# A change to a kernel

A Trainium2 kernel in raw Bass. Each change is traced through the code before it is run; then its result is given, and at the end why.

## The inputs

From the reference program:

~~~python
kernel_name = 'mk_gnn_resnorm_d2_gnn_r8_a1c2d4'
~~~

The reference program's inputs, by name, type and shape:

~~~text
x: float32 [6250, 128]
src: int32 [106250]
dst: int32 [106250]
edge_attr_128: float32 [106250, 128]
L0_gnn_W: float32 [256, 384]
L0_gnn_b: float32 [256]
L0_gnn_gamma: float32 [256]
L0_gnn_beta: float32 [256]
L1_gnn_W1: float32 [128, 64]
L1_gnn_b1: float32 [64]
L1_gnn_W2: float32 [64, 128]
L1_gnn_b2: float32 [128]
L1_gnn_gamma: float32 [128]
L1_gnn_beta: float32 [128]
~~~

## The kernel

This version passes the check below. Parts that the changes do not touch are left out, as marked.

~~~python
from contextlib import ExitStack
import concourse.bass as bass
from concourse import mybir
ALU = mybir.AluOpType
ACT = mybir.ActivationFunctionType
AX_X = mybir.AxisListType.X
F32 = mybir.dt.float32
BF16 = mybir.dt.bfloat16
I32 = mybir.dt.int32
I16 = mybir.dt.int16
F16 = mybir.dt.float16
PE_ENGINE = mybir.EngineType.PE
DVE_ENGINE = mybir.EngineType.DVE
P = 128
N_NODES, N_EDGES, H = 6250, 106250, 128
Z = 2 * H
BLOCKS = -(-N_NODES // P)
ROWS = BLOCKS * P
LAST = N_NODES - (BLOCKS - 1) * P
T_IN = N_EDGES // P
TAIL = N_EDGES - P * T_IN
T_ALL = T_IN + 1
G_IN = 10
N_GROUPS_IN = T_IN // G_IN
G = 8
SLOTS = -(-((N_EDGES + BLOCKS * (P - 1)) // P) // (2 * G)) * (2 * G)
N_GROUPS = SLOTS // G
HALF = SLOTS // 2
REC = H + 2
BN_EPS = 1e-5
LN_EPS = 1e-5
ALPHA = 0.2
INVALID = 127 * P
def wait(eng, semaphore, value):
    if not isinstance(value, int) or value > 0:
        eng.wait_ge(semaphore, value)
def settle(eng, turns):
    eng.sem_inc(turns, 1)
def groups(eng, front, back, n, slots, lag=1):
    def turn(g, s, use):
        if not isinstance(g, int) or g < n:
            front(g, s, use)
        if back is not None and not (isinstance(g, int) and g < lag):
            back(g - lag, (s - lag) % slots, use if s >= lag else use - 1)
    for g in range(2 * slots):
        turn(g, g % slots, g // slots + 1)
    with eng.Fori(2, n // slots) as it:
        for s in range(slots):
            turn(slots * it + s, s, it + 1)
    if back is not None:
        for g in range(n, n + lag):
            turn(g, g % slots, g // slots + 1)
def build(nc, x, src, dst, edge, W, bias, gamma0, beta0, W1, b1, W2, b2, gamma1, beta1, out):
    ctx = ExitStack()
    with ctx:
        def sb(name, shape, dt):
# ... lines 57 to 68 stand in the diff
        ones = sb("ones", [P, P], F32)
        tri = sb("tri", [P, P], F32)
        iota1 = sb("iota1", [P, P], F32)
        iota1b = sb("iota1b", [P, P], BF16)
        iota1h = sb("iota1h", [P, P], F16)
        iota_t = sb("iota_t", [P, SLOTS], F16)
        row0 = sb("row0", [P, P], F32)
        blk_row = sb("blk_row", [1, 2, P * 7], I32)
        srcloc = sb("srcloc", [P, SLOTS], F32)
        l1_loc = sb("l1_loc", [P, SLOTS], F32)
        l1_idx = sb("l1_idx", [P, SLOTS], I32)
        weT = sb("weT", [P, Z], F32)
        stat = sb("stat", [P, 16], F32)
        bn_s = stat[:, 0:2]
        bn_t = stat[:, 2:4]
        ARENA = 39000
        arena = sb("arena", [P, ARENA], F32)
        cursor = [0]
        def fresh(at=0):
            cursor[0] = at
        def tmp(shape, dt):
            n = 1
            for s in shape:
                n *= s
            words = n if dt in (F32, I32) else -(-n // 2)
            v = arena[:, cursor[0]:cursor[0] + words]
            cursor[0] += words
            assert cursor[0] <= ARENA, cursor[0]
            if dt != F32:
                v = v.bitcast(dt)
                if dt in (BF16, I16, F16):
                    v = v[:, 0:n]
            if len(shape) == 2:
                v = v.rearrange("p (a b) -> p a b", a=shape[0])
            elif len(shape) == 3:
                v = v.rearrange("p (a b c) -> p a b c", a=shape[0], b=shape[1])
            return v
        psum = ctx.enter_context(nc.psum_tensor("psum", [P, 8, 512], F32))
        def bank(i):
            return psum[:, i, :]
        src_i = tmp([T_ALL], I32)
        dst_i = tmp([T_ALL], I32)
        loc1 = tmp([T_ALL], F32)
        row_i = tmp([T_ALL], I32)
        lane_f = tmp([T_ALL], F32)
        tile_f = tmp([T_ALL], F32)
        v_a = tmp([T_ALL], F32)
        v_b = tmp([T_ALL], F32)
# ... lines 117 to 123 stand in the diff
                work[n] for n in ("tiles", "tend", "tstart", "tcmp", "blkf", "blki", "tnum"))
            def vector(dve):
                def after(ins):
                    after.n += 1
                    ins.then_inc(s["chain"], 1)
                    dve.wait_ge(s["chain"], after.n)
                after.n = 0
                for b in range(BLOCKS):
                    if b >= 4:
                        dve.wait_ge(s["counted"], b - 3)
                    if scalar_counts:
                        nc.vector.tensor_scalar(h_ring[:, b % 4, :], hi, float(b), None, ALU.is_equal).then_inc(s["hot"], 1)
                    else:
                        nc.vector.tensor_scalar(h_ring[:, b % 4, :], hi, float(b), None, ALU.is_equal, ALU.add,
                                                accum_out=cnt[:, b:b + 1]).then_inc(s["counted"], 1)
                dve.wait_ge(s["tot"], 1)
                total, before = bank(7)[:, 0:BLOCKS], bank(7)[:, 64:64 + BLOCKS]
                after(nc.vector.tensor_scalar(tnum, total, 127.0, None, ALU.add))
                after(nc.vector.tensor_scalar(tnum, tnum, 7, None, ALU.logical_shift_right))
                after(nc.vector.tensor_copy(tiles, tnum))
                after(nc.vector.tensor_tensor_scan(tend, tiles, tiles, 0.0, ALU.add, ALU.bypass))
# ... lines 145 to 150 stand in the diff
                dve.wait_ge(s["chain"], after.n)
                after(nc.vector.tensor_reduce(blkf, tcmp, op=ALU.add, axis=AX_X))
                after(nc.vector.tensor_scalar(blkf, blkf, float(BLOCKS - 1), None, ALU.min))
                nc.vector.tensor_copy(blki, blkf).then_inc(s["blk"], 1)
                nc.vector.memset(pos, 0.0).then_inc(s["pick"], 1)
                for b in range(BLOCKS):
                    if b >= 4:
                        dve.wait_ge(s["pick"], b - 2)
                    nc.vector.tensor_scalar(h_ring[:, b % 4, :], hi, float(b), None, ALU.is_equal).then_inc(s["hot2"], 1)
                    scan = psum[:, 2 * (b % 2):2 * (b % 2) + 2, :].rearrange("p a b -> p (a b)")[:, 0:T_ALL]
                    dve.wait_ge(s["hot2"], b + 1)
                    if b >= 2:
                        dve.wait_ge(s["pick"], b)
                    nc.vector.tensor_tensor_scan(scan, h_ring[:, b % 4, :], h_ring[:, b % 4, :], offs[:, b:b + 1],
                                                 ALU.add, ALU.bypass).then_inc(s["scan"], 1)
                    dve.wait_ge(s["scan"], b + 1)
                    dve.wait_ge(s["pick"], b + 1)
                    nc.vector.copy_predicated(pos, h_ring[:, b % 4, :].bitcast(I16), scan).then_inc(s["pick"], 1)
                dve.wait_ge(s["pick"], BLOCKS + 1)
            def scalar(act):
                for b in range(BLOCKS):
# ... lines 172 to 174 left out
                    nc.scalar.activation(work["junk"][:, b % 2, :], h_ring[:, b % 4, :], ACT.Copy,
                                         accum_out=cnt[:, b:b + 1]).then_inc(s["counted"], 1)
            def tensor(pe):
                pe.wait_ge(s["counted"], BLOCKS)
                nc.tensor.matmul(bank(7)[:, 0:BLOCKS], ones[:], cnt, start=True, stop=True)
                nc.tensor.matmul(bank(7)[:, 64:64 + BLOCKS], tri[:], cnt, start=True, stop=True).then_inc(s["tot"], 1)
# ... lines 181 to 187 left out
        def place_work(junk):
            w = dict(tiles=tmp([BLOCKS], F32), tend=tmp([BLOCKS], F32), tstart=tmp([BLOCKS], F32),
                     tcmp=tmp([7, BLOCKS], F32), blkf=tmp([7], F32), blki=tmp([7], I32), tnum=tmp([BLOCKS], I32),
                     tile_id=tmp([7], F32))
            if junk:
                w["junk"] = tmp([2, T_ALL], BF16)
            return w
        fresh(EARLY)
        w_sb = tmp([2, 3 * H], F32)
        wabT = tmp([2 * Z], F32)
        bias_bc = tmp([Z], F32)
        xT = tmp([2, P], F32)
        a_f = tmp([4, Z], F32)
        b_f = tmp([4, Z], F32)
        hi = tmp([T_ALL], F32)
        hi_i = tmp([T_ALL], I32)
        pos = tmp([T_ALL], F32)
        pos_i = tmp([T_ALL], I32)
        h_ring = tmp([4, T_ALL + 1], BF16)[:, :, 0:T_ALL]
# ... lines 207 to 225 stand in the diff
                sp.wait_ge(s_ci, 3)
                for ids, col in ((src, src_i), (dst, dst_i)):
                    sp.dma_start(col[:, 0:T_IN], ids[0:P * T_IN].rearrange("(p t) -> p t", p=P)).then_inc(s_load, 16)
                    sp.dma_start(col[0:TAIL, T_IN:T_ALL], ids[P * T_IN:N_EDGES].rearrange("(p t) -> p t", t=1)).then_inc(s_load, 16)
                sp.dma_start(w_sb, W.rearrange("(h p) k -> p h k", p=P)).then_inc(s_w, 16)
# ... lines 231 to 242 stand in the diff
                nc.gpsimd.memset(dst_i[:, T_IN:T_ALL], INVALID).then_inc(s_ci, 1)
                nc.gpsimd.memset(x_sb[:, BLOCKS - 1, :], 0.0).then_inc(s_ci, 1)
                nc.gpsimd.memset(zeros, 0.0).then_inc(s_zero, 1)
# ... lines 246 to 266 stand in the diff
                        nc.gpsimd.tensor_tensor(a, a, aparts[:, b, 0, :], ALU.subtract).then_inc(s_r1, 1)
                    if b >= 1:
# ... lines 269 to 274 stand in the diff
                act.wait_ge(s_wt, 1)
                nc.scalar.activation(wabT, bank(4), ACT.Copy).then_inc(s_we, 1)
                nc.scalar.activation(weT[:], bank(5)[:, 0:Z], ACT.Copy).then_inc(s_we, 1)
                def xt(b):
                    act.wait_ge(s_xt, b + 1)
                    if b >= 2:
                        act.wait_ge(s_ab, b - 1)
                    nc.scalar.activation(xT[:, b % 2, :], bank(6)[:, 0:P], ACT.Copy).then_inc(s_xe, 1)
                xt(0)
                for b in range(BLOCKS + 1):
                    if b + 1 < BLOCKS:
                        xt(b + 1)
                    if b < BLOCKS:
                        act.wait_ge(s_ab, b + 1)
                        nc.scalar.activation(aparts[:, b, 0, :], bank(4 + b % 2)[:, 0:Z], ACT.Copy).then_inc(s_ac, 1)
                        if b >= 4:
                            act.wait_ge(s_sp, b - 3)
                            act.wait_ge(s_bst[b % 4], 16 * (b // 4))
# ... lines 293 to 302 left out
            def _(dve):
                n = [0]
                def after(ins):
                    n[0] += 1
                    ins.then_inc(s_kc, 1)
                    dve.wait_ge(s_kc, n[0])
                dve.wait_ge(s_load, 64)
                after(nc.vector.tensor_scalar(hi_i, src_i, 7, None, ALU.logical_shift_right))
                after(nc.vector.tensor_copy(hi, hi_i))
                after(nc.vector.tensor_scalar(pos_i, src_i, P - 1, None, ALU.bitwise_and))
                dve.wait_ge(s_const, N_CONST)
                pv(dve)
                after(nc.vector.tensor_scalar(loc1, pos_i, 1.0, None, ALU.add))
                after(nc.vector.tensor_copy(pos_i, pos))
                after(nc.vector.tensor_scalar(hi_i, pos_i, P - 1, None, ALU.bitwise_and))
                after(nc.vector.tensor_scalar(pos_i, pos_i, 7, None, ALU.logical_shift_right))
                after(nc.vector.tensor_copy(hi, pos_i))
                after(nc.vector.scalar_tensor_tensor(pos, hi_i, float(SLOTS), hi, ALU.mult, ALU.add))
                after(nc.vector.tensor_copy(row_i, pos))
            @block.tensor
            def _(pe):
                pe.wait_ge(s_w, 32)
                pe.wait_ge(s_const, N_CONST)
# ... lines 326 to 329 left out
                last.then_inc(s_wt, 1)
                pt(pe)
                pe.wait_ge(s_x, 32)
                pe.wait_ge(s_we, 2)
                def transpose(b):
                    if b >= 1:
                        pe.wait_ge(s_xe, b)
                    nc.tensor.transpose(bank(6)[:, 0:P], x_sb[:, b, :], ident[:]).then_inc(s_xt, 1)
                transpose(0)
                for b in range(BLOCKS):
                    if b + 1 < BLOCKS:
                        transpose(b + 1)
                    pe.wait_ge(s_xe, b + 1)
                    if b >= 2:
                        pe.wait_ge(s_bc, b - 1)
                    nc.tensor.matmul(bank(4 + b % 2), xT[:, b % 2, :], wabT, start=True, stop=False)
                    nc.tensor.matmul(bank(4 + b % 2)[:, 0:Z], row0[:], bias_bc, start=False, stop=True).then_inc(s_ab, 1)
        fresh(EARLY)
# ... lines 348 to 360 stand in the diff
        l_a = tmp([SLOTS], F32)
        l_b = tmp([SLOTS], I32)
        l_c = tmp([SLOTS], I32)
        assert cursor[0] <= APARTS_AT, (cursor[0], APARTS_AT)
        s_kc2, s_const2 = sem("key_chain2"), sem("const2")
        pv2, _, pt2, ps2 = place_steps("bydst", hi2, pos2, cnt2, offs2, h_ring2, pwork2, False)
        s_el = [sem(f"edges_loaded{i}") for i in range(2)]
        s_er = [sem(f"rows_ready{i}") for i in range(2)]
        s_es = [sem(f"rows_scattered{i}") for i in range(2)]
        s_tl, s_tr, s_ts = sem("tail_loaded"), sem("tail_ready"), sem("tail_scattered")
# ... lines 371 to 377 stand in the diff
                sp.dma_start(t_buf[0:TAIL, 0:H], edge[P * T_IN:N_EDGES, :]).then_inc(s_tl, 16)
                def load(g, s):
                    sp.dma_start(e_buf[:, s, :, 0:H], edge_in[:, bass.ds(g * G_IN, G_IN), :]).then_inc(s_el[s], 16)
                load(0, 0)
                load(1, 1)
                with sp.Fori(1, N_GROUPS_IN // 2) as it:
                    for s in range(2):
                        sp.wait_ge(s_es[s], it * (16 * G_IN))
                        settle(sp, s_sp_turn)
                        load(2 * it + s, s)
                sp.wait_ge(s_es[0], (N_GROUPS_IN // 2) * 16 * G_IN)
                load(N_GROUPS_IN - 1, 0)
                ps2(sp, 1)
            @block.scalar
            def _(act):
                def fill(g, s):
                    cols = bass.ds(g * G_IN, G_IN)
                    nc.scalar.activation(e_buf[:, s, :, H:H + 1].bitcast(I32).rearrange("p g a -> p (g a)"), dst_i[:, cols], ACT.Copy).then_inc(s_er[s], 1)
                    nc.scalar.activation(e_buf[:, s, :, H + 1:H + 2].rearrange("p g a -> p (g a)"), loc1[:, cols], ACT.Copy).then_inc(s_er[s], 1)
                    nc.scalar.activation(e_idx[:, s, :], row_i[:, cols], ACT.Copy).then_inc(s_er[s], 1)
                nc.scalar.activation(t_buf[:, H:H + 1].bitcast(I32), dst_i[:, T_IN:T_ALL], ACT.Copy).then_inc(s_tr, 1)
                nc.scalar.activation(t_buf[:, H + 1:H + 2], loc1[:, T_IN:T_ALL], ACT.Copy).then_inc(s_tr, 1)
                fill(0, 0)
                fill(1, 1)
                with act.Fori(1, N_GROUPS_IN // 2) as it:
                    for s in range(2):
                        act.wait_ge(s_es[s], it * (16 * G_IN))
                        fill(2 * it + s, s)
# ... lines 406 to 408 left out
            def _(pool):
                nc.gpsimd.iota(pwork2["tile_id"], [[1, 7]], base=0, channel_multiplier=7, allow_small_or_imprecise_dtypes=True).then_inc(s_const2, 1)
                def scatter(it1, s):
# ... lines 412 to 414 left out
                    for k in range(G_IN):
                        nc.gpsimd.indirect_dma_start(rec_rows, bass.IndirectOffsetOnAxis(e_idx[:, s, k:k + 1], 0),
# ... lines 417 to 419 left out
                nc.gpsimd.indirect_dma_start(rec_rows, bass.IndirectOffsetOnAxis(row_i[0:TAIL, T_IN:T_ALL], 0),
                                             t_buf[0:TAIL, :], None).then_inc(s_ts, 16)
                with pool.Fori(0, N_GROUPS_IN // 2) as it:
                    for s in range(2):
                        scatter(it + 1, s)
# ... lines 425 to 429 left out
            def _(dve):
                n = [0]
                def after(ins):
                    n[0] += 1
                    ins.then_inc(s_kc2, 1)
                    dve.wait_ge(s_kc2, n[0])
# ... lines 436 to 440 left out
                after(nc.vector.tensor_scalar(pos_j2, pos_i2, P - 1, None, ALU.bitwise_and))
                after(nc.vector.tensor_scalar(lane_f, pos_j2, 1.0, None, ALU.add))
                after(nc.vector.tensor_scalar(pos_i2, pos_i2, 7, None, ALU.logical_shift_right))
                after(nc.vector.tensor_copy(tile_f, pos_i2))
                after(nc.vector.tensor_scalar(hi2[:, T_IN:T_ALL], hi2[:, T_IN:T_ALL], 64.0, 4096.0, ALU.is_ge, ALU.mult))
                after(nc.vector.tensor_tensor(tile_f[:, T_IN:T_ALL], tile_f[:, T_IN:T_ALL], hi2[:, T_IN:T_ALL], ALU.add))
                after(nc.vector.tensor_scalar(pos_i2, src_i, 2, None, ALU.logical_shift_right))
                after(nc.vector.tensor_copy(v_a, pos_i2))
                after(nc.vector.tensor_scalar(pos_i2, src_i, 3, None, ALU.bitwise_and))
                after(nc.vector.tensor_scalar(pos_j2, dst_i, P - 1, None, ALU.bitwise_and))
                after(nc.vector.tensor_scalar(pos2, pos_i2, 256.0, 1.0, ALU.mult, ALU.add))
                after(nc.vector.tensor_tensor(v_b, pos2, pos_j2, ALU.add))
                def hots(t, s, used):
                    if used is not None:
                        dve.wait_ge(s_list, used)
                    col = bass.ds(t, 1)
                    nc.vector.tensor_scalar(hot_tile[:, s, :], iota_t[:], tile_f[:, col], None, ALU.is_equal)
                    for k, v in enumerate((v_a, v_b)):
# ... lines 459 to 469 stand in the diff
                after(nc.vector.tensor_copy(l_b.rearrange("p (a n) -> p a n", a=2), both[:, 2:4, :]))
                after(nc.vector.tensor_scalar(l_c, l_b, 255, None, ALU.bitwise_and))
                after(nc.vector.tensor_copy(l1_loc[:], l_c))
                after(nc.vector.tensor_scalar(l_c, l_b, 8, None, ALU.logical_shift_right))
                after(nc.vector.scalar_tensor_tensor(l1_idx[:], l_a, 4.0, l_c, ALU.mult, ALU.add))
            @block.tensor
            def _(pe):
                pt2(pe)
                def product(t1, s, start, stop):
                    pe.wait_ge(s_hot, t1)
                    for k in range(2):
                        for h in range(2):
                            last = nc.tensor.matmul(bank(4 + 2 * k + h)[:, 0:HALF], hot_lane[:, s, k, :],
# ... lines 483 to 493 stand in the diff
        rec = tmp([YS, YG, REC], F32)
        bg = tmp([YS, YG, Z], F32)
        zb = tmp([YS, YG, Z], F32)
        hot = tmp([YS, YG, P], BF16)
        hotT = tmp([YS, YG, P], BF16)
        eT = tmp([YS, YG, P], F32)
        acc = tmp([2, 2 * Z], F32)
        assert cursor[0] <= APARTS_AT, (cursor[0], APARTS_AT)
        s_rl = [sem(f"rec_loaded{i}") for i in range(YS)]
        s_bg = [sem(f"b_gathered{i}") for i in range(YS)]
        s_zs = [sem(f"z_stored{i}") for i in range(YS)]
        s_oh, s_oht, s_ohe, s_et, s_ee = sem("hot"), sem("hot_transposed"), sem("hotT_copied"), sem("e_transposed"), sem("eT_copied")
        s_zp, s_za, s_sq, s_acc, s_accz, s_sl = sem("z_product"), sem("z_added"), sem("z_squared"), sem("squares_added"), sem("z_accumulated"), sem("srcloc_copied")
        s_fin, s_fc, s_gb = sem("sums_done"), sem("stat_chain"), sem("gamma_loaded")
        acc_z = bank(7)
        sums = bank(0)
        with nc.Block() as block:
            @block.sync
            def _(sp):
# ... lines 513 to 515 left out
                def load(g, s, use):
# ... lines 517 to 521 left out
                    sp.dma_start(rec[:, s, :, :], rec_d[:, bass.ds(g * YG, YG), :]).then_inc(s_rl[s], 16)
                groups(sp, load, None, Y_GROUPS, YS)
            @block.gpsimd
            def _(pool):
                def gather(g, s, use):
# ... lines 527 to 529 left out
                    for k in range(YG):
                        nc.gpsimd.indirect_dma_start(bg[:, s, k, :], None, b_tab,
                                                     bass.IndirectOffsetOnAxis(rec[:, s, k, H:H + 1].bitcast(I32), 0)).then_inc(s_bg[s], 16)
# ... lines 533 to 536 left out
            def _(dve):
                def hots(g, s, use):
                    wait(dve, s_rl[s], use * 16)
                    wait(dve, s_oht, g - 3)
                    for k in range(YG):
                        last = nc.vector.tensor_scalar(hot[:, s, k, :], iota1b[:], rec[:, s, k, H + 1:H + 2], None, ALU.is_equal)
                    last.then_inc(s_oh, 1)
                def add(g, s, use):
                    wait(dve, s_bg[s], use * (16 * YG))
                    wait(dve, s_zs[s], (use - 1) * 16)
                    for q in range(2):
                        wait(dve, s_zp, 2 * g + (q + 1))
                        nc.vector.tensor_tensor(zb[:, s, 2 * q:2 * q + 2, :].rearrange("p a z -> p (a z)"), bank(3 + q % 2),
                                                bg[:, s, 2 * q:2 * q + 2, :].rearrange("p a z -> p (a z)"), ALU.add).then_inc(s_za, 1)
# ... lines 551 to 554 left out
                        nc.vector.tensor_tensor(acc_z, zb[:, s, 2 * q:2 * q + 2, :].rearrange("p a z -> p (a z)"), acc_z, ALU.add).then_inc(s_accz, 1)
                def accumulate(n, b):
                    wait(dve, s_sq, n + 1)
                    wait(dve, s_acc, n + 1)
                    nc.vector.tensor_tensor(acc[:, 0, :], bank(5 + b), acc[:, 0, :], ALU.add).then_inc(s_acc, 1)
                nc.vector.memset(acc[:, 0, :], 0.0).then_inc(s_acc, 1)
                nc.vector.memset(acc_z, 0.0).then_inc(s_accz, 1)
                groups(dve, hots, add, Y_GROUPS, YS, lag=2)
# ... lines 563 to 566 left out
                def after(ins):
                    n[0] += 1
                    ins.then_inc(s_fc, 1)
                    dve.wait_ge(s_fc, n[0])
# ... lines 571 to 573 left out
                after(nc.vector.tensor_scalar(mean, sums[:, 0:2], 1.0 / N_EDGES, None, ALU.mult))
                after(nc.vector.tensor_scalar(ex2, sums[:, 2:4], 1.0 / N_EDGES, None, ALU.mult))
                after(nc.vector.tensor_tensor(var, mean, mean, ALU.mult))
                after(nc.vector.tensor_tensor(var, ex2, var, ALU.subtract))
                after(nc.vector.tensor_scalar(var, var, 0.0, BN_EPS, ALU.max, ALU.add))
                dve.wait_ge(s_fin, 2)
                after(nc.vector.reciprocal(ex2, var))
                after(nc.vector.tensor_tensor(bn_s, ex2, stat[:, 4:6], ALU.mult))
                after(nc.vector.tensor_tensor(mean, mean, bn_s, ALU.mult))
                after(nc.vector.tensor_tensor(bn_t, stat[:, 6:8], mean, ALU.subtract))
                after(nc.vector.tensor_scalar(stat[:, 4:5], bn_s[:, 0:1], -1.0, None, ALU.mult))
                after(nc.vector.tensor_scalar(stat[:, 5:6], bn_t[:, 0:1], -1.0, None, ALU.mult))
            @block.scalar
            def _(act):
                def copies(g, s, use):
                    wait(act, s_rl[s], use * 16)
                    nc.scalar.activation(srcloc[:, bass.ds(g * YG, YG)], rec[:, s, :, H + 1:H + 2].rearrange("p g a -> p (g a)"), ACT.Copy).then_inc(s_sl, 1)
# ... lines 591 to 595 left out
                def square(g, s, use):
# ... lines 597 to 600 left out
                    act.dma_start(z_d[:, bass.ds(g * YG, YG), :], zb[:, s, :, :]).then_inc(s_zs[s], 16)
# ... lines 602 to 607 left out
            def _(pe):
# ... lines 609 to 619 left out
                def product(g, s, use):
                    _, blocks = nc.values_load_multi_w_load_instructions(
                        blk_row[0:1, 0, bass.ds(g * YG, YG)], engines=[PE_ENGINE], min_val=0, max_val=BLOCKS - 1,
                        skip_runtime_bounds_check_because="the ids are clamped when made")
                    wait(pe, s_ohe, g + 1)
                    wait(pe, s_ee, g + 1)
                    for q in range(2):
                        wait(pe, s_za, 2 * g + (q - 1))
                        for a in range(2):
                            k = 2 * q + a
                            zp = bank(3 + q % 2)[:, a * Z:(a + 1) * Z]
                            nc.tensor.matmul(zp, eT[:, s, k, :], weT[:], start=True, stop=False)
                            for part in range(3):
                                rhs = aparts[:, bass.ds(blocks[k], 1), part, :].rearrange("p a z -> p (a z)")
                                last = nc.tensor.matmul(zp, hotT[:, s, k, :], rhs, start=False, stop=(part == 2))
                        last.then_inc(s_zp, 1)
                groups(pe, transposes, product, Y_GROUPS, YS)
# ... lines 637 to 639 left out
                for h in range(2):
                    for col, which in ((h, 1), (2 + h, 0)):
                        for a in range(2):
                            last = nc.tensor.matmul(sums[:, col:col + 1], acc[:, which, a * Z + h * H:a * Z + (h + 1) * H], ones[:, 0:1],
# ... lines 644 to 646 left out
        fresh()
# ... lines 648 to 656 left out
        s_zl = [sem(f"z_loaded{i}") for i in range(2)]
        (s_hf, s_zt, s_ex, s_va, s_cl, s_lg, s_sig, s_spl, s_msgT, s_mt, s_mc, s_sc, s_fl) = (
            sem(n) for n in ("hot32", "z_transposed", "exps", "v_scaled", "exps_held", "logs", "sigmoid",
                             "softplus", "messageT", "message_transposed", "message_copied", "segment_product", "segment_added"))
        def halves(eng, step, lag):
            for m in range(12):
                step(m, m % 4, m // 4)
            with eng.Fori(3, N_HALVES // 4) as it:
                for j in range(4):
                    step(4 * it + j, j, it)
            for m in range(N_HALVES, N_HALVES + lag):
                step(m, m % 4, m // 4)
        def there(n):
            return not isinstance(n, int) or 0 <= n < N_HALVES
        with nc.Block() as block:
            @block.sync
            def _(sp):
                def load(g, s, use):
                    wait(sp, s_zt, 2 * g - 2)
                    settle(sp, s_sp_turn)
                    sp.dma_start(zl[:, s, :, :], z_d[:, bass.ds(g * G, G), :]).then_inc(s_zl[s], 16)
                groups(sp, load, None, N_GROUPS, 2)
            @block.tensor
            def _(pe):
                def step(m, j, it):
                    if there(m):
                        h, s = j % 2, j // 2
                        wait(pe, s_zl[s], it * 16 + 16)
# ... lines 685 to 707 left out
                halves(pe, step, AT_SUM)
            @block.scalar
            def _(act):
                def step(m, j, it):
# ... lines 712 to 729 left out
                halves(act, step, AT_LOG)
            @block.gpsimd
            def _(pool):
                def step(m, j, it):
                    n, h, r = m - AT_MULT, (j - AT_MULT) % 2, (j - AT_MULT) % 4
                    if there(n):
# ... lines 736 to 738 left out
                        nc.gpsimd.tensor_tensor(mT[:, h, :], spl[:, h, :], sig[:, r, :], ALU.mult).then_inc(s_msgT, 1)
                halves(pool, step, AT_MULT)
            @block.vector
            def _(dve):
                def step(m, j, it):
# ... lines 744 to 755 left out
                    if there(n):
                        _, blocks = nc.values_load_multi_w_load_instructions(
                            blk_row[0:1, 0, bass.ds(n * 4, 4)], engines=[DVE_ENGINE], min_val=0, max_val=BLOCKS - 1,
                            skip_runtime_bounds_check_because="the ids are clamped when made")
                        wait(dve, s_sc, n + 1)
                        for k in range(4):
                            wait(dve, s_fl, 4 * n + (k - 1) + 2)
                            dest = agg[:, k % 2, bass.ds(blocks[k], 1), :].rearrange("p a f -> p (a f)")
                            nc.vector.tensor_tensor(dest, bank(SUMS)[:, k * P:(k + 1) * P], dest, ALU.add).then_inc(s_fl, 1)
# ... lines 765 to 769 left out
                    if there(n):
                        wait(dve, s_sc, n - 3)
                        for k in range(4):
                            col = srcloc[:, n * 4 + k:n * 4 + k + 1] if isinstance(n, int) else srcloc[:, bass.ds(n * 4 + k, 1)]
                            last = nc.vector.tensor_scalar(hotf[:, r, k, :], iota1[:], col, None, ALU.is_equal)
# ... lines 775 to 777 left out
                halves(dve, step, AT_ADD)
# ... lines 779 to 781 left out
        s_n, s_nq, s_xs = sem("norm0_chain"), sem("norm0_root"), sem("x1_stored")
        def bc(v):
            return v.unsqueeze(2).broadcast_to([P, BLOCKS, H])
        def layernorm(after, root, y, scr, eps):
            mean, var, rs = red[:, 0, :], red[:, 1, :], red[:, 2, :]
            after(nc.vector.tensor_reduce(mean, y, op=ALU.add, axis=AX_X))
            after(nc.vector.tensor_scalar(mean, mean, 1.0 / H, None, ALU.mult))
            after(nc.vector.tensor_tensor(y, y, bc(mean), ALU.subtract))
            after(nc.vector.tensor_tensor(scr, y, y, ALU.mult))
            after(nc.vector.tensor_reduce(var, scr, op=ALU.add, axis=AX_X))
            after(nc.vector.tensor_scalar(var, var, 1.0 / H, eps, ALU.mult, ALU.add))
            root()
            after(nc.vector.reciprocal(rs, var))
            after(nc.vector.tensor_tensor(y, y, bc(rs), ALU.mult))
        with nc.Block() as block:
            @block.vector
            def _(dve):
                n = [0]
                def after(ins):
                    n[0] += 1
                    ins.then_inc(s_n, 1)
                    dve.wait_ge(s_n, n[0])
# ... lines 804 to 807 left out
                after(nc.vector.tensor_tensor(y, y, agg[:, 1, :, :], ALU.add))
                after(nc.vector.scalar_tensor_tensor(fl(y), fl(x_sb[:]), 2.0, fl(y), ALU.mult, ALU.add))
# ... lines 810 to 822 left out
        x1_at = cursor[0] - 8 * BLOCKS - BLOCKS * (H + 1)
        fresh()
        xg = tmp([2, G, H + 1], F32)
        hotg = tmp([2, G, P], F32)
        gi = tmp([2, G], I32)
        gl = tmp([2, G], F32)
        agg1 = tmp([2, BLOCKS, H + 1], F32)
        assert cursor[0] <= x1_at, (cursor[0], x1_at)
        s_xg = [sem(f"x1_gathered{i}") for i in range(2)]
        s_gi, s_hg, s_sg, s_fg = sem("list_columns"), sem("hot_by_dst"), sem("average_product"), sem("average_added")
        with nc.Block() as block:
            @block.scalar
            def _(act):
                def columns(g, s, use):
                    wait(act, s_xg[s], (use - 1) * (16 * G))
                    wait(act, s_hg, g - 1)
                    nc.scalar.activation(gi[:, s, :], l1_idx[:, bass.ds(g * G, G)], ACT.Copy).then_inc(s_gi, 1)
                    nc.scalar.activation(gl[:, s, :], l1_loc[:, bass.ds(g * G, G)], ACT.Copy).then_inc(s_gi, 1)
                groups(act, columns, None, N_GROUPS, 2)
            @block.gpsimd
            def _(pool):
                def gather(g, s, use):
# ... lines 845 to 847 left out
                    for k in range(G):
                        nc.gpsimd.indirect_dma_start(xg[:, s, k, :], None, x1_tab, bass.IndirectOffsetOnAxis(gi[:, s, k:k + 1], 0)).then_inc(s_xg[s], 16)
                groups(pool, gather, None, N_GROUPS, 2)
            @block.tensor
            def _(pe):
                def product(g, s, use):
                    wait(pe, s_hg, g + 1)
                    wait(pe, s_xg[s], use * (16 * G))
                    for q in range(4):
                        wait(pe, s_fg, 8 * g - 16 + 2 * q + 4)
                        for a in range(2):
                            last = nc.tensor.matmul(bank(4 * s + q)[:, a * 256:a * 256 + H + 1], hotg[:, s, 2 * q + a, :], xg[:, s, 2 * q + a, :],
                                                    start=True, stop=True)
                        last.then_inc(s_sg, 1)
                groups(pe, product, None, N_GROUPS, 2)
            @block.vector
            def _(dve):
                def hots(g, s, use):
                    wait(dve, s_gi, 2 * g + 2)
                    wait(dve, s_sg, 4 * g - 4)
                    for k in range(G):
                        last = nc.vector.tensor_scalar(hotg[:, s, k, :], iota1[:], gl[:, s, k:k + 1], None, ALU.is_equal)
                    last.then_inc(s_hg, 1)
                def add(g, s, use):
                    _, blocks = nc.values_load_multi_w_load_instructions(
                        blk_row[0:1, 1, bass.ds(g * G, G)], engines=[DVE_ENGINE], min_val=0, max_val=BLOCKS - 1,
                        skip_runtime_bounds_check_because="the ids are clamped when made")
                    for q in range(4):
                        wait(dve, s_sg, 4 * g + (q + 1))
                        for a in range(2):
                            k = 2 * q + a
                            wait(dve, s_fg, 8 * g + (k + 1))
                            dest = agg1[:, a, bass.ds(blocks[k], 1), :].rearrange("p a f -> p (a f)")
                            nc.vector.tensor_tensor(dest, bank(4 * s + q)[:, a * 256:a * 256 + H + 1], dest, ALU.add).then_inc(s_fg, 1)
                nc.vector.memset(agg1[:, 0, :, :], 0.0).then_inc(s_fg, 1)
                nc.vector.memset(agg1[:, 1, :, :], 0.0).then_inc(s_fg, 1)
                groups(dve, hots, add, N_GROUPS, 2)
# ... lines 885 to 891 left out
        assert cursor[0] <= x1_at
        s_wl, s_t1, s_t1c, s_m1, s_m1c, s_m2, s_m2c = (sem(n) for n in (
            "w12_loaded", "x1_transposed", "x1T_copied", "mlp1", "mlp1_relu", "mlp2", "mlp2_copied"))
        s_f, s_fq, s_fc2, s_out = sem("finish_chain"), sem("finish_asked"), sem("finish_root"), sem("out_stored")
        CH = [(b, min(4, BLOCKS - b)) for b in range(0, BLOCKS, 4)]
        with nc.Block() as block:
            @block.sync
            def _(sp):
# ... lines 900 to 903 left out
                for i, v in enumerate((b2, gamma1, beta1)):
                    sp.dma_start(bc3[:, i, :], v.rearrange("(a n) -> a n", a=1).broadcast_to([P, H])).then_inc(s_wl, 16)
                sp.wait_ge(s_fq, 5)
                sp.dma_start(out[0:(BLOCKS - 1) * P, :].rearrange("(b p) f -> p b f", p=P), enh[:, 0:BLOCKS - 1, :]).then_inc(s_out, 16)
                sp.dma_start(out[(BLOCKS - 1) * P:N_NODES, :], enh[0:LAST, BLOCKS - 1, :]).then_inc(s_out, 16)
# ... lines 909 to 954 left out
            def _(dve):
                n = [0]
                def after(ins):
                    n[0] += 1
                    ins.then_inc(s_f, 1)
                    dve.wait_ge(s_f, n[0])
# ... lines 961 to 967 left out
                after(nc.vector.tensor_tensor(sm, sm, sc, ALU.add))
                after(nc.vector.tensor_scalar(cntv, sm[:, :, H:H + 1].rearrange("p b a -> p (b a)"), 1.0, None, ALU.max))
                after(nc.vector.reciprocal(cntv, cntv))
                after(nc.vector.tensor_tensor(sm[:, :, 0:H], sm[:, :, 0:H], bc(cntv), ALU.mult))
                after(nc.vector.tensor_tensor(sm[:, :, 0:H], x1[:, :, 0:H], sm[:, :, 0:H], ALU.subtract))
                after(nc.vector.tensor_tensor(sm[:, :, 0:H], sm[:, :, 0:H], sm[:, :, 0:H], ALU.mult))
                after(nc.vector.tensor_reduce(red[:, 3, :], sm[:, :, 0:H], op=ALU.add, axis=AX_X))
                dve.sem_inc(s_fq, 1)
                bcv = lambda i: bc3[:, i, :].unsqueeze(1).broadcast_to([P, BLOCKS, H])
                dve.wait_ge(s_m2c, len(CH))
                after(nc.vector.tensor_tensor(enh, enh, bcv(0), ALU.add))
                dve.wait_ge(s_fq, 2)
                after(nc.vector.tensor_scalar(red[:, 3, :], red[:, 3, :], ALPHA, None, ALU.mult))
                after(nc.vector.tensor_tensor(enh, enh, bc(red[:, 3, :]), ALU.mult))
                after(nc.vector.tensor_tensor(enh, enh, x1[:, :, 0:H], ALU.add))
                layernorm(after, root, enh, x_sb[:], LN_EPS)
                after(nc.vector.tensor_tensor(enh, enh, bcv(1), ALU.mult))
                after(nc.vector.tensor_tensor(enh, enh, bcv(2), ALU.add))
                after(nc.vector.tensor_tensor(enh, enh, x1[:, :, 0:H], ALU.add))
# ... lines 987 to 990 left out
def kernel(**inputs):
# ... lines 992 to 997 left out
    for name in _INS:
        a = _np.ascontiguousarray(inputs[name])
        arrays[f"in_{name}"] = a
        args.append(nc.dram_tensor(f"in_{name}", a.shape, _mybir.dt.from_np(a.dtype), kind="ExternalInput").ap())
    args.append(nc.dram_tensor("out_0", (N_NODES, H), _mybir.dt.float32, kind="ExternalOutput").ap())
# ... lines 1003 to 1005 left out
~~~

## The check

Each version is built for the chip and then run in the instruction-level simulator with its race detector on. The run must end, and the outputs must be finite and agree with the reference within bounds. A version can fail by a data race, a semaphore race, a deadlock, NaN or inf, wrong values, a read of memory that it has not written, or a refusal by the build. The simulator fills memory that was never written with NaN and refuses most reads of bytes that still belong to an earlier tile.

## Change 1, to the kernel above

~~~diff
--- before.py
+++ after.py
@@ -57,12 +57,12 @@
             return ctx.enter_context(nc.sbuf_tensor(name, shape, dt))
         def sem(name):
             return ctx.enter_context(nc.semaphore(name))
-        rec_d = nc.dram_tensor("rec_d", (P, SLOTS, REC), F32).ap()
+        rec_rows = nc.dram_tensor("rec_d", ((SLOTS + 1) * P, REC), F32).ap()
+        rec_d = rec_rows[0:SLOTS * P].rearrange("(p t) r -> p t r", p=P)
         b_tab = nc.dram_tensor("b_tab", (ROWS, Z), F32).ap()
         z_d = nc.dram_tensor("z_d", (P, SLOTS, Z), F32).ap()
         x1_tab = nc.dram_tensor("x1_tab", (ROWS, H + 1), F32).ap()
         blk_d = nc.dram_tensor("blk_d", (2, P, 7), I32).ap()
-        rec_rows = rec_d.rearrange("p t r -> (p t) r")
         x_sb = sb("x_sb", [P, BLOCKS, H], F32)
         ident = sb("ident", [P, P], F32)
         identb = sb("identb", [P, P], BF16)
@@ -117,7 +117,7 @@
         EARLY = cursor[0]
         APARTS_AT = ARENA - BLOCKS * 3 * Z // 2
         aparts = arena[:, APARTS_AT:ARENA].bitcast(BF16).rearrange("p (b k z) -> p b k z", b=BLOCKS, k=3)
-        def place_steps(tag, hi, pos, cnt, offs, h_ring, work, scalar_counts):
+        def place_steps(tag, hi, pos, cnt, offs, h_ring, work, scalar_counts, pads=None):
             s = {n: sem(f"{tag}_{n}") for n in
                  ("hot", "counted", "tot", "hot2", "scan", "pick", "chain", "blk", "blkd", "blkr")}
             tiles, tend, tstart, tcmp, blkf, blki, tnum = (
@@ -145,6 +145,8 @@
                 after(nc.vector.tensor_tensor(tstart, tend, tiles, ALU.subtract))
                 after(nc.vector.tensor_scalar(tstart, tstart, 128.0, -1.0, ALU.mult, ALU.add))
                 after(nc.vector.tensor_tensor(offs, before, tstart, ALU.add))
+                if pads is not None:
+                    pads(after, total, tiles, tend)
                 for c in range(7):
                     nc.vector.tensor_scalar(tcmp[:, c, :], tend, work["tile_id"][:, c:c + 1], None, ALU.is_le).then_inc(s["chain"], 1)
                 after.n += 7
@@ -207,19 +209,32 @@
         cnt = tmp([BLOCKS], F32)
         offs = tmp([BLOCKS], F32)
         pwork = place_work(True)
-        Z_RUN, Z_REP = 4, 20
-        ZERO_TILES = Z_RUN * Z_REP
-        zeros = tmp([Z_RUN * REC], F32)
+        zeros = tmp([REC], F32)
+        PAD_COLS = BLOCKS + (SLOTS - T_ALL)
+        pad_row = tmp([PAD_COLS], F32)
+        pad_is = tmp([PAD_COLS], F32)
+        pad_i = tmp([PAD_COLS], I32)
+        lane, no_row, first_row = tmp([1], F32), tmp([1], F32), tmp([1], F32)
         assert cursor[0] <= APARTS_AT, (cursor[0], APARTS_AT)
         s_const, s_ci, s_load, s_x, s_w = sem("const"), sem("const_int"), sem("ids_loaded"), sem("x_loaded"), sem("w_loaded")
         s_turn, s_sp_turn = sem("pool_turns"), sem("sync_turns")
-        s_zero, s_zeroed, s_kc = sem("zeros_ready"), sem("rec_zeroed"), sem("key_chain")
+        s_zero, s_pad, s_padded, s_kc = sem("zeros_ready"), sem("pads_found"), sem("pads_written"), sem("key_chain")
         s_wt, s_we, s_xt, s_xe = sem("w_transposed"), sem("w_copied"), sem("x_transposed"), sem("x_copied")
         s_ab, s_ac, s_bc, s_am = sem("ab_product"), sem("a_copied"), sem("b_copied"), sem("a_middle")
         s_r1, s_sp = sem("a_rest"), sem("a_split")
         s_bst = [sem(f"b_stored{i}") for i in range(4)]
-        pv, pa, pt, ps_ = place_steps("bysrc", hi, pos, cnt, offs, h_ring, pwork, True)
-        N_CONST = 11
+        N_CONST = 14
+        def find_pads(after, total, tiles, tend):
+            at_end, behind = slice(0, BLOCKS), slice(BLOCKS, PAD_COLS)
+            after(nc.vector.scalar_tensor_tensor(pad_is[:, at_end], tiles, float(P), total, ALU.mult, ALU.subtract))
+            after(nc.vector.tensor_scalar(pad_is[:, at_end], pad_is[:, at_end], lane, float(P), ALU.add, ALU.is_ge))
+            after(nc.vector.tensor_scalar(pad_row[:, behind], iota1[:, 0:SLOTS - T_ALL], tend[:, BLOCKS - 1:BLOCKS], None, ALU.add))
+            after(nc.vector.tensor_copy(pad_row[:, at_end], tend))
+            after(nc.vector.tensor_scalar(pad_is[:, behind], pad_row[:, behind], float(SLOTS), None, ALU.is_le))
+            after(nc.vector.tensor_scalar(pad_row, pad_row, first_row, None, ALU.add))
+            after(nc.vector.tensor_tensor(pad_row, pad_row, pad_is, ALU.mult))
+            nc.vector.tensor_scalar(pad_i, pad_row, no_row, None, ALU.add).then_inc(s_pad, 1)
+        pv, pa, pt, ps_ = place_steps("bysrc", hi, pos, cnt, offs, h_ring, pwork, True, find_pads)
         with nc.Block() as block:
             @block.sync
             def _(sp):
@@ -231,12 +246,7 @@
                 sp.dma_start(bias_bc, bias.rearrange("(a n) -> a n", a=1).broadcast_to([P, Z])).then_inc(s_w, 16)
                 sp.dma_start(x_sb[:, 0:BLOCKS - 1, :], x[0:(BLOCKS - 1) * P, :].rearrange("(b p) f -> p b f", p=P)).then_inc(s_x, 16)
                 sp.dma_start(x_sb[0:LAST, BLOCKS - 1, :], x[(BLOCKS - 1) * P:N_NODES, :]).then_inc(s_x, 16)
-                sp.wait_ge(s_zero, 2)
-                for c in range(SLOTS // ZERO_TILES):
-                    sp.dma_start(rec_d[:, c * ZERO_TILES:(c + 1) * ZERO_TILES, :].rearrange("p (a t) r -> p a (t r)", a=Z_REP),
-                                 zeros.unsqueeze(1).broadcast_to([P, Z_REP, Z_RUN * REC])).then_inc(s_zeroed, 16)
                 ps_(sp, 0)
-                sp.wait_ge(s_zeroed, 16 * (SLOTS // ZERO_TILES))
             @block.gpsimd
             def _(pool):
                 nc.gpsimd.memset(src_i[:, T_IN:T_ALL], INVALID).then_inc(s_ci, 1)
@@ -246,21 +256,27 @@
                 nc.gpsimd.memset(ident[:], 0.0).then_inc(s_const, 1)
                 nc.gpsimd.memset(ones[:], 1.0).then_inc(s_const, 1)
                 pool.wait_ge(s_zero, 1)
-                nc.gpsimd.memset(zeros.bitcast(I32).rearrange("p (t r) -> p t r", r=REC)[:, :, H:H + 1], N_NODES).then_inc(s_zero, 1)
+                nc.gpsimd.memset(zeros.bitcast(I32)[:, H:H + 1], N_NODES).then_inc(s_zero, 1)
                 for ramp, first in ((iota1[:], 1), (iota1b[:], 1), (iota1h[:], 1), (iota_t[:], 0)):
                     nc.gpsimd.iota(ramp, [[1, ramp.shape[1]]], base=first, channel_multiplier=0,
                                    allow_small_or_imprecise_dtypes=True).then_inc(s_const, 1)
                 nc.gpsimd.iota(pwork["tile_id"], [[1, 7]], base=0, channel_multiplier=7, allow_small_or_imprecise_dtypes=True).then_inc(s_const, 1)
-                pool.wait_ge(s_const, 7)
+                for col, first, step in ((lane, 0, 1), (no_row, P * SLOTS, 1), (first_row, -1 - P * SLOTS, SLOTS - 1)):
+                    nc.gpsimd.iota(col, [[1, 1]], base=first, channel_multiplier=step, allow_small_or_imprecise_dtypes=True).then_inc(s_const, 1)
+                pool.wait_ge(s_const, 10)
                 nc.gpsimd.affine_select(out=ident[:], in_=ident[:], compare_op=ALU.not_equal, fill=1.0, base=0,
                                         pattern=[[-1, P]], channel_multiplier=1).then_inc(s_const, 1)
                 nc.gpsimd.affine_select(out=tri[:], in_=ones[:], compare_op=ALU.is_gt, fill=0.0, base=0,
                                         pattern=[[1, P]], channel_multiplier=-1).then_inc(s_const, 1)
                 nc.gpsimd.affine_select(out=row0[:], in_=ones[:], compare_op=ALU.is_equal, fill=0.0, base=0,
                                         pattern=[[0, P]], channel_multiplier=1).then_inc(s_const, 1)
-                pool.wait_ge(s_const, 10)
+                pool.wait_ge(s_const, 13)
                 nc.gpsimd.tensor_copy(identb[:], ident[:]).then_inc(s_const, 1)
+                pool.wait_ge(s_zero, 2)
+                pool.wait_ge(s_pad, 1)
                 for b in range(BLOCKS + 1):
+                    for c in range(2 * b, min(2 * b + 2, PAD_COLS)):
+                        nc.gpsimd.indirect_dma_start(rec_rows, bass.IndirectOffsetOnAxis(pad_i[:, c:c + 1], 0), zeros, None).then_inc(s_padded, 16)
                     if b < BLOCKS:
                         a = a_f[:, b % 4, :]
                         pool.wait_ge(s_ac, 2 * b + 2)
@@ -269,6 +285,7 @@
                         pool.wait_ge(s_am, b)
                         nc.gpsimd.tensor_tensor(aparts[:, b - 1, 2, :], a_f[:, (b - 1) % 4, :], aparts[:, b - 1, 1, :],
                                                 ALU.subtract).then_inc(s_sp, 1)
+                pool.wait_ge(s_padded, 16 * PAD_COLS)
             @block.scalar
             def _(act):
                 pa(act)
@@ -348,13 +365,19 @@
         e_buf = tmp([2, G_IN, REC], F32)
         e_idx = tmp([2, G_IN], I32)
         t_buf = tmp([REC], F32)
-        hot_tile = tmp([2, SLOTS], F16)
-        hot_lane = tmp([2, 2, P], F16)
+        HOTS = 5
+        hot_tile = tmp([HOTS, SLOTS], F16)
         hi2 = tmp([T_ALL], F32)
         pos2 = tmp([T_ALL], F32)
         pos_i2 = tmp([T_ALL], I32)
         pos_j2 = tmp([T_ALL], I32)
+        ring_at = cursor[0]
         h_ring2 = tmp([4, T_ALL + 1], BF16)[:, :, 0:T_ALL]
+        ring_end = cursor[0]
+        fresh(ring_at)
+        hot_lane = tmp([HOTS, 2, P], F16)
+        assert cursor[0] <= ring_end
+        fresh(ring_end)
         cnt2 = tmp([BLOCKS], F32)
         offs2 = tmp([BLOCKS], F32)
         pwork2 = place_work(False)
@@ -371,7 +394,7 @@
         s_hot, s_list = sem("one_hots"), sem("list_product")
         edge_in = edge[0:P * T_IN, :].rearrange("(p t) f -> p t f", p=P)
         UL = 10
-        assert T_IN % UL == 0 and N_NODES < ROWS
+        assert T_IN % UL == 0 and UL % HOTS == 0 and N_NODES < ROWS
         with nc.Block() as block:
             @block.sync
             def _(sp):
@@ -459,11 +482,11 @@
                         last = nc.vector.tensor_scalar(hot_lane[:, s, k, :], iota1h[:], lane_f[:, col], v[:, col], ALU.is_equal, ALU.mult)
                     last.then_inc(s_hot, 1)
                 for t in range(UL):
-                    hots(t, t % 2, t - 1 if t >= 2 else None)
+                    hots(t, t % HOTS, t + 1 - HOTS if t >= HOTS else None)
                 with dve.Fori(1, T_IN // UL) as it:
                     for k in range(UL):
-                        hots(it * UL + k, k % 2, it * UL + (k - 1))
-                hots(T_IN, T_IN % 2, T_IN - 1)
+                        hots(it * UL + k, k % HOTS, it * UL + (k + 1 - HOTS))
+                hots(T_IN, T_IN % HOTS, T_ALL - HOTS)
                 dve.wait_ge(s_list, T_ALL)
                 both = psum[:, 4:8, 0:HALF]
                 after(nc.vector.tensor_copy(l_a.rearrange("p (a n) -> p a n", a=2), both[:, 0:2, :]))
@@ -483,11 +506,11 @@
                                                     hot_tile[:, s, h * HALF:(h + 1) * HALF], start=start, stop=stop)
                     last.then_inc(s_list, 1)
                 for t in range(UL):
-                    product(t + 1, t % 2, t == 0, False)
+                    product(t + 1, t % HOTS, t == 0, False)
                 with pe.Fori(1, T_IN // UL) as it:
                     for k in range(UL):
-                        product(it * UL + (k + 1), k % 2, False, False)
-                product(T_ALL, T_IN % 2, False, True)
+                        product(it * UL + (k + 1), k % HOTS, False, False)
+                product(T_ALL, T_IN % HOTS, False, True)
         fresh()
         YG, YS = 4, 4
         Y_GROUPS = SLOTS // YG
~~~

### Trace

1. Hunks in order.
- DRAM: `rec_rows` becomes the tensor, `(SLOTS + 1) * P` rows; `rec_d` is a view of its first `SLOTS*P` rows.
- `place_steps` gains `pads`, called after `offs` is made.
- Block 1 buffers: `zeros` shrinks to `[REC]`; `pad_row`, `pad_is`, `pad_i`, `lane`, `no_row`, `first_row` are new. Semaphores `s_pad` and `s_padded` replace `s_zeroed`; `N_CONST` is 14.
- The SP zero fill and its waits go. Pool gets three iotas, shifted `s_const` waits, waits on `s_zero` and `s_pad`, and 98 indirect scatters.
- Block 2: the one-hot rings go from 2 to 5 slots; `hot_lane` lies over `h_ring2`; the waits change.

2. Constants. BLOCKS = 49, T_IN = 830, TAIL = 10, T_ALL = 831. (106250 + 6223)//128 = 878, rounded up to a multiple of 16: SLOTS = 880. PAD_COLS = 49 + 49 = 98. `iota1[:, 0:49]` lies inside 128 columns.

3. Space, block 1, in words. EARLY = 8*831 = 6648. Adding w_sb 768, wabT 512, bias_bc 256, xT 256, a_f and b_f 2048 gives 10488. Four id arrays of 831 give 13812, h_ring 1664 gives 15476, cnt and offs give 15574, pwork 560 + 831 gives 16965, zeros 130, pads 294 and three columns give 17392. APARTS_AT = 39000 - 18816 = 20184. It fits.

4. Space, block 2. 6648 + 2600 + 20 + 130 = 9398; hot_tile 5*880/2 = 2200 gives 11598; 3324 gives 14922; ring 1664 gives 16586; 98 and 560 give 17244; three lists of 880 give 19884. The limit is 20184 words, so 300 words (1200 bytes) remain. `hot_lane` needs 5*2*128/2 = 640 words, under the ring's 1664.

5. Are the pad rows right? `total` is the edge count of a block, equal on all partitions through the `ones` matmul; the INVALID ids have hi = 127 and match no block. `tiles*128 - total` is the number of holes h. `h + lane >= 128` selects lanes 128-h..127, the unused end of the last tile. An empty block has h = 0 and selects nothing. With h = 3: lanes 125 to 127.

6. Row value: `tend - 1 - P*SLOTS + p*(SLOTS-1)`, times 1, plus `P*SLOTS + p`, equals `p*SLOTS + tend - 1`. That matches `hi_i*SLOTS + hi` for edge rows (lane times SLOTS plus tile). An unselected lane gets 112640 + p, inside the (881*128 = 112768)-row tensor. All values are below 2^24, so fp32 is exact.

7. Behind the last tile: values tend_last + 1 .. tend_last + 49, kept where <= 880, so tiles tend_last..879. tend_last is at least ceil(106250/128) = 831, so 49 columns suffice. Edges plus pads therefore cover every one of the 112640 rows once; the zero fill is replaced without a gap. The pad content keeps N_NODES in column H and 0 in H+1, as before.

8. Operands. The first instruction of `find_pads` has `tiles` in SBUF and `total` in PSUM: one PSUM input, allowed for VectorE. Bank 7 is written only by the count matmuls, behind `tot`; the visible later PE work uses banks 4 to 6, the scans banks 0 to 3. Pointer scalars are fp32 `[P,1]`. Each step passes through `after`; the last increments `s_pad`, and no later DVE instruction reads `pad_i`.

9. Constants semaphore: 2 memsets, 4 ramps, tile_id = 7, plus 3 = 10, selects 13, identb 14. The waits 10, 13 and `N_CONST` 14 agree. DVE waits for 14 before `pv`, so lane, no_row and first_row are written. The N_NODES memset is waited through `s_zero` 2 before the scatters.

10. Does Pool's wait on `s_pad` close a cycle? DVE reaches it through loads, `counted` from ACT, and `tot` from PE. ACT runs `pa` before it needs anything from `s_sp`; PE runs `pt` before the A/B products, and its waits before that are `s_w`, `s_const` and the counts. Pool posted all constants before waiting. Lines 326-329 are left out, but the visible edges are acyclic. Pool only starts its splits later.

11. Scatter loop: b = 0 issues columns 0, 1; b = 24 issues 48, 49; b = 48 issues 96, 97; b = 49 has an empty range. 98 scatters, and `s_padded` ends at 1568, the waited value. The wait ends the Pool program before block 2 reuses `zeros` and `pad_i` or scatters edge rows.

12. Do the scatters conflict among themselves? Real pad rows are distinct. Row 112640 + lane, however, is written by many scatters in flight: lane 0 of each end-of-block column always goes to row 112640. The Trainium skill says DMAs on one queue are not ordered in their writes. Within one DMA the indices are unique, as its duplicate rule asks. Across DMAs the bytes are identical and no `rec_d` read reaches those rows, so values cannot change. What remains is whether the detector tracks data-dependent DRAM rows. The existing edge scatters run unordered on disjoint rows of the same `rec_rows`, so a whole-tensor overlap is evidently not what it reports; that leaves exact-row tracking as the open risk.

13. One-hot ring. Tile t overwrites slot t % 5, used by tile t-5, whose product brings `s_list` to t-4. For t = 5 the wait is 1; for it = 1, k = 0 it is 6 with t = 10; the last, t = 830, waits 826 = T_ALL - 5. PE uses slots k % 5, and 10 % 5 = 0 keeps them aligned; the last slot is 0 on both sides. `s_hot` waits of t+1 are unchanged.

14. `hot_lane` over `h_ring2`: with `scalar_counts` False the ring has only DVE readers. `pv2` ends with `pick` >= BLOCKS + 1, after the last predicated copy, and `hots` is later on DVE. PE reads `hot_lane` only after `s_hot`. This closes the overlay.

15. Weighing. Index arithmetic, coverage, space, counts and the ring all hold. The riskiest new access is the repeated write to the spare rows; for real rows the closing line is `pool.wait_ge(s_padded, 16 * PAD_COLS)`, while the spare rows are never read. The forecast is a pass, with a data race over the spare rows as the main alternative.

Verdict before the run: it passes the check (chance of passing: 77 in 100).

### Result

The version failed with a data race.

~~~text
RaceCondition: Single-core race (core 0)
WRITE(rec_d) without proper synchronization with prior op WRITE(rec_d) that updates pads_written to 16, but this WRITE only waited on pads_written >= 0. Both are SDMA packets (numbered per (queue, engine) ring, over the whole run, in the order their producers registered them): prior is packet #0 on SWDGE queue 0 (qPoolDynamic) engine 0; current is packet #1 on SWDGE queue 0 (qPoolDynamic) engine 0: same ring (engine 0), but no packet from #0 up to (not including) #1 carries DMB or WB, and a bit on the later packet itself orders nothing before it. Remedy: DMB or WB on the earlier packet (or one [cut]
Prior Instruction I-96 :  PL DMACopy out=[dt.float32@rec_d_set:[[130, 112768], [1, 130]]] in=[dt.float32@arena_set+16965:[[39000, 128], [1, 130]], dt.int32@arena_set+17291:[[39000, 128], [1, 1]], R[Pool_last_index_94]] queue=qPoolDynamic mode=Copy oob_is_err=True cce_op=AluOpType.bypass single_packet=False ant_dge_precooked=False  update:S[pads_written]+=16
Current Instruction I-99 :  PL DMACopy out=[dt.float32@rec_d_set:[[130, 112768], [1, 130]]] in=[dt.float32@arena_set+16965:[[39000, 128], [1, 130]], dt.int32@arena_set+17292:[[39000, 128], [1, 1]], R[Pool_last_index_97]] queue=qPoolDynamic mode=Copy oob_is_err=True cce_op=AluOpType.bypass single_packet=False ant_dge_precooked=False  update:S[pads_written]+=16
~~~

## Trying a fix

Step 12 found it, and step 15 named it: I-96 and I-99 scatter columns 0 and 1 (offsets 17291, 17292), packets #0 and #1, with `pads_written` unwaited. Unselected lanes repeat `no_row`. A repair needs a separate spare row per column and lane; waits would serialise 98 scatters.

~~~diff
--- before.py
+++ after.py
@@ -58,5 +58,5 @@
         def sem(name):
             return ctx.enter_context(nc.semaphore(name))
-        rec_rows = nc.dram_tensor("rec_d", ((SLOTS + 1) * P, REC), F32).ap()
+        rec_rows = nc.dram_tensor("rec_d", ((SLOTS + BLOCKS + (SLOTS - T_ALL)) * P, REC), F32).ap()
         rec_d = rec_rows[0:SLOTS * P].rearrange("(p t) r -> p t r", p=P)
         b_tab = nc.dram_tensor("b_tab", (ROWS, Z), F32).ap()
@@ -215,5 +215,5 @@
         pad_is = tmp([PAD_COLS], F32)
         pad_i = tmp([PAD_COLS], I32)
-        lane, no_row, first_row = tmp([1], F32), tmp([1], F32), tmp([1], F32)
+        lane, no_row, first_row = tmp([1], F32), tmp([PAD_COLS], F32), tmp([1], F32)
         assert cursor[0] <= APARTS_AT, (cursor[0], APARTS_AT)
         s_const, s_ci, s_load, s_x, s_w = sem("const"), sem("const_int"), sem("ids_loaded"), sem("x_loaded"), sem("w_loaded")
@@ -233,6 +233,7 @@
             after(nc.vector.tensor_scalar(pad_is[:, behind], pad_row[:, behind], float(SLOTS), None, ALU.is_le))
             after(nc.vector.tensor_scalar(pad_row, pad_row, first_row, None, ALU.add))
+            after(nc.vector.tensor_tensor(pad_row, pad_row, no_row, ALU.subtract))
             after(nc.vector.tensor_tensor(pad_row, pad_row, pad_is, ALU.mult))
-            nc.vector.tensor_scalar(pad_i, pad_row, no_row, None, ALU.add).then_inc(s_pad, 1)
+            nc.vector.tensor_tensor(pad_i, pad_row, no_row, ALU.add).then_inc(s_pad, 1)
         pv, pa, pt, ps_ = place_steps("bysrc", hi, pos, cnt, offs, h_ring, pwork, True, find_pads)
         with nc.Block() as block:
@@ -262,6 +263,6 @@
                                    allow_small_or_imprecise_dtypes=True).then_inc(s_const, 1)
                 nc.gpsimd.iota(pwork["tile_id"], [[1, 7]], base=0, channel_multiplier=7, allow_small_or_imprecise_dtypes=True).then_inc(s_const, 1)
-                for col, first, step in ((lane, 0, 1), (no_row, P * SLOTS, 1), (first_row, -1 - P * SLOTS, SLOTS - 1)):
-                    nc.gpsimd.iota(col, [[1, 1]], base=first, channel_multiplier=step, allow_small_or_imprecise_dtypes=True).then_inc(s_const, 1)
+                for col, first, step in ((lane, 0, 1), (no_row, P * SLOTS, 1), (first_row, -1, SLOTS)):
+                    nc.gpsimd.iota(col, [[P, col.shape[1]]], base=first, channel_multiplier=step, allow_small_or_imprecise_dtypes=True).then_inc(s_const, 1)
                 pool.wait_ge(s_const, 10)
                 nc.gpsimd.affine_select(out=ident[:], in_=ident[:], compare_op=ALU.not_equal, fill=1.0, base=0,
~~~

Unselected entries become 112640 + 128*c + lane, at most 125183 in 978*128 = 125184 rows, so no two pad scatters share a row. Selected entries remain p*SLOTS + tend - 1, exactly in fp32. The 97 extra words end at 17489, below 20184, and `N_CONST` stays 14. The risk is a detector that treats whole indirect destinations as overlapping, or a second fault later in the run; the edge scatters speak against the first. Chance of passing: 83 in 100.

The patched version passed the check.

The run confirms that giving each column its own 128 spare rows ends the race; the patched version was not run on a chip. The patch cures the fault: no two pad scatters share a row, and no wait is added between them, so the scatters stay in flight together. It costs 97 * 128 = 12416 more DRAM rows, 97 more words and one more VectorE instruction. The printed lines show no other place to mend. The try's remark that the edge scatters speak against whole-destination overlap rests on lines 412 to 414 and 417 to 419, which are left out, so whether a wait stands between those scatters cannot be read. The passing run settles the point, since the pad scatters have no wait on one another.

## Why change 1 failed

Within one ring, a write after an earlier write is not ordered, and a wait that comes after all the copies orders none of them against another; the Trainium skill's DMA page likewise leaves two DMAs through one engine unordered. Before the change, the zero fill wrote disjoint column ranges and had no spare row.

On a chip the values would not suffer. Lane p always sends the same bytes of `zeros`, and `rec_d`, the view that is read, stops before row 112640. Only the checker objects.

The trace in hindsight. The false step is step 15's forecast of a pass. Step 12 had found the pair, and its statement that equal bytes leave the values unchanged is true, but the check as stated makes no exception for a data race whose bytes are equal or never read.

Step 12 left exact-row tracking as the open risk, and that risk decided the run. The patched version bears this out: its 98 scatters still go out with no wait on one another, and they pass once their rows are disjoint. That fits a checker that compares actual rows, for which a repeated spare row is a conflict whatever the bytes.

Steps 6, 7, 9 and 13, with the row values, the coverage, the constants and the ring slots, hold.

To carry over. When several unwaited indirect scatters send their unused lanes to a dummy row, compute the dummy index for any two of them, successive or not. If it repeats and nothing orders the two writes, this checker reports a write-write race even for equal bytes that nobody reads.
